# A change to a kernel

A Trainium2 kernel in raw Bass. Each change is traced through the code before it is run; then its result is given, and at the end why.

## The inputs

From the reference program:

~~~python
kernel_name = 'mk_gnn_preln_d2_gnn_r32_1f9c1e'
~~~

The reference program's inputs, by name, type and shape:

~~~text
x: float32 [3125, 64]
src: int32 [53125]
dst: int32 [53125]
edge_attr_16: float32 [53125, 16]
L0_gnn_Wk: float32 [4, 16, 16]
L0_gnn_Wq: float32 [4, 16, 16]
L0_gnn_Wv: float32 [4, 16, 16]
L0_gnn_wk1_w: float32 [16, 16]
L0_gnn_wk1_b: float32 [16]
L0_gnn_wk2_w: float32 [16, 16]
L0_gnn_wk2_b: float32 [16]
L0_gnn_wkl_w: float32 [16, 16]
L0_gnn_wkl_b: float32 [16]
L0_gnn_wv1_w: float32 [16, 16]
L0_gnn_wv1_b: float32 [16]
L0_gnn_wv2_w: float32 [16, 16]
L0_gnn_wv2_b: float32 [16]
L0_gnn_wvl_w: float32 [16, 16]
L0_gnn_wvl_b: float32 [16]
L0_gnn_cen_w: float32 [64, 64]
L0_gnn_cen_b: float32 [64]
L0_gnn_out_w: float32 [64, 64]
L0_gnn_out_b: float32 [64]
L0_gnn_ln_g: float32 [64]
L0_gnn_ln_b: float32 [64]
L1_gnn_fc_w: float32 [512, 64]
L1_gnn_attn_l: float32 [8, 64]
L1_gnn_attn_r: float32 [8, 64]
L1_gnn_gat_bias: float32 [512]
L1_gnn_bn1_gamma: float32 [512]
L1_gnn_bn1_beta: float32 [512]
L1_gnn_w1: float32 [1024, 512]
L1_gnn_b1: float32 [1024]
L1_gnn_w2: float32 [64, 1024]
L1_gnn_b2: float32 [64]
L1_gnn_bn2_gamma: float32 [64]
L1_gnn_bn2_beta: float32 [64]
~~~

## The kernel

This version passes the check below. Parts that the changes do not touch are left out, as marked.

~~~python
from contextlib import ExitStack
import numpy as np
import concourse.bass as bass
from concourse import mybir
F32 = mybir.dt.float32
BF16 = mybir.dt.bfloat16
F16 = mybir.dt.float16
I32 = mybir.dt.int32
ALU = mybir.AluOpType
ACT = mybir.ActivationFunctionType
AXX = mybir.AxisListType.X
PE = mybir.EngineType.PE
DVE = mybir.EngineType.DVE
SP = mybir.EngineType.SP
P = 128
B = 64
G = 4
GS = 8
BK = 16
WIN = 8
BIG = 3.0e38
def bc(ap, shape):
    return ap.to_broadcast(shape)
class Link:
    def __init__(self, eng, sem):
        self.eng, self.sem, self.base, self.n = eng, sem, 0, 0
    def __call__(self, ins):
        self.n += 1
        ins.then_inc(self.sem, 1)
        self.eng.wait_ge(self.sem, self.base + self.n)
    def loop(self, start, it, per):
        self.base, self.n = it * per + start, 0
def upto(it, par, k=1):
    return it * (2 * k) + k * (par + 1)
def tiles(it, par):
    return bass.ds(it * (2 * G) + par * G, G)
class Env:
    pass
# ... lines 39 to 44 stand in the diff
def banks(nc, st, name, shape):
    size = int(np.prod(shape[1:]))
    full = -(-size // BANK) * BANK
    t = st.enter_context(nc.psum_tensor(name, [P, full], F32))
    v = t[0:shape[0], 0:size]
    if len(shape) == 3:
        v = v.rearrange("p (a b) -> p a b", a=shape[1])
    return v
def masks(nc, E, sb, s_mask):
    E.ones = sb("ones", [P, P], F32)
    E.ident = sb("ident", [P, P], F32)
    E.identb = sb("identb", [P, P], BF16)
    E.identh = sb("identh", [P, P], F16)
    E.notafter = sb("notafter", [P, P], F16)
    E.fold = sb("fold", [P, 2, B], F16)
    E.twoI = sb("twoI", [B, 2, B], F32)
    E.lane_i = sb("lane_i", [P, 2], I32)
    E.lane = sb("lane", [P, 1], F32)
    E.iotab = sb("iotab", [P, B], BF16)
    E.after = sb("after", [P, P], F32)
    E.iota_i = sb("iota_i", [P, E.NPX], I32)
    E.iota = sb("iota", [P, E.NPX], F32)
def masks_pool(nc, pool, E, s_ones, s_mask):
    nc.gpsimd.memset(E.ones[:, :], 1.0).then_inc(s_ones, 1)
    pool.wait_ge(s_ones, 1)
    for out, cmp, way in ((E.ident, ALU.is_equal, 1), (E.after, ALU.is_gt, -1)):
        nc.gpsimd.affine_select(out=out[:, :], in_=E.ones[:, :], pattern=[[-way, P]], compare_op=cmp, fill=0.0,
                                base=0, channel_multiplier=way)
    nc.gpsimd.iota(E.lane_i[:, 0:1], pattern=[[0, 1]], base=0, channel_multiplier=1)
    nc.gpsimd.iota(E.iota_i[:, :], pattern=[[1, E.NPX]], base=0, channel_multiplier=0).then_inc(s_mask, 1)
# ... lines 75 to 79 left out
        self.ohT = sb(n + "_ohT", [P, 2, GS, P], F16)
        self.tab = sb(n + "_tab", [P, 2, GS + 1, B], F16)
        self.M = sb(n + "_M", [P, GS, P], F16)
        self.tmp = sb(n + "_tmp", [P, GS, B], F32)
# ... lines 84 to 100 left out
def nth(it, par, k=1):
    return it * 2 + par + k
def group(it, par, ahead=0):
    return bass.ds(it * (2 * GS) + (par + ahead) * GS, GS)
def onehot(nc, E, out, part, tile0, n=B):
    return nc.vector.tensor_tensor(out, bc(E.iota[:, None, 0:n], [P, G, n]),
                                   bc(part[:, bass.ds(tile0, G)][:, :, None], [P, G, n]), ALU.is_equal)
def rank_line_in(nc, sp, R, lines, it, par):
    sp.wait_ge(R.ohT_ready, nth(it, par, 1))
    sp.dma_start(R.line[:, par], bc(lines[:, group(it, par, 2), :], [P, GS, P])).then_inc(R.line_in[par], 16)
def rank_first_lines(nc, sp, R, lines):
    for par in (0, 1):
        sp.dma_start(R.line[:, par], bc(lines[:, par * GS:(par + 1) * GS, :], [P, GS, P])).then_inc(R.line_in[par], 16)
def rank_onehots(nc, E, R, keys, tiles_, par):
    nc.vector.tensor_tensor(R.ohhi[:, par], bc(E.iotab[:, None, None, :], [P, GS, 2, B]),
                            bc(keys[:, 0, tiles_][:, :, None, None], [P, GS, 2, B]), ALU.is_equal)
    nc.vector.tensor_tensor(R.ohlo[:, par], bc(E.iotab[:, None, :], [P, GS, B]),
                            bc(keys[:, 1, tiles_][:, :, None], [P, GS, B]), ALU.is_equal).then_inc(R.oh_ready, 1)
def rank_onehots_turned(nc, dve, E, R, par, loaded):
    dve.wait_ge(R.line_in[par], loaded)
    nc.vector.tensor_scalar(R.ohT[:, par], R.line[:, par], E.lane[:, 0:1], None, ALU.is_equal).then_inc(R.ohT_ready, 1)
def rank_tensor_counts(nc, R, par):
    for i in range(GS):
        nc.tensor.matmul(R.psP[par][:, i:, :], R.ohhi[:, par, i].rearrange("p k c -> p (k c)"),
                         bc(R.ohlo[:, par, i, None, :], [P, GS - i, B]), start=(i == 0), stop=False)
def rank_tensor_base(nc, E, R, par):
    nc.tensor.matmul(R.psP[par][:, :, :], E.fold[:, :, :].rearrange("p k c -> p (k c)"), bc(R.tab[:, 1 - par, GS, None, :], [P, GS, B]),
                     start=False, stop=True).then_inc(R.sums_ready, 1)
def rank_tensor_same(nc, E, R, par):
    for q in (0, GS // 2):
        nc.tensor.matmul(R.psE[:, q:q + GS // 2, :], E.identh[:, :], bc(E.notafter[:, None, :], [P, GS // 2, P]),
                         start=True, stop=False)
        for j in range(q, q + GS // 2):
            last = nc.tensor.matmul(R.psE[:, j, :], R.ohT[0:B, par, j, :], R.ohT[0:B, par, j, :], start=False,
                                    stop=(j == q + GS // 2 - 1))
    last.then_inc(R.same_ready, 1)
def rank_tensor_start(nc, pe, E, R, T0):
    nc.tensor.matmul(R.psP[1][:, GS - 1, :], E.twoI[:, :, :].rearrange("p k c -> p (k c)"), T0, start=True, stop=True).then_inc(R.sums_ready, 1)
    pe.wait_ge(R.oh_ready, 1)
    rank_tensor_counts(nc, R, 0)
    pe.wait_ge(R.tab_ready, 1)
# ... lines 142 to 148 stand in the diff
    rank_tensor_base(nc, E, R, 1 - par)
    pe.wait_ge(R.M_ready, nth(it, par, 1))
    pe.wait_ge(R.look_free, nth(it, par, 1))
    for j in range(GS):
        nc.tensor.matmul(R.psL[:, j, :], R.ohT[:, par, j, :], R.tab[:, par, j, :], start=(j == 0), stop=False)
# ... lines 154 to 159 stand in the diff
    act.wait_ge(R.sums_ready, 1)
    nc.scalar.activation(R.tab[:, 1, GS], R.psP[1][:, GS - 1, :], ACT.Copy).then_inc(R.high_ready, 1)
def rank_scalar_high(nc, act, R, par, sums):
    act.wait_ge(R.sums_ready, sums)
    nc.scalar.activation(R.tab[:, par, 1:], R.psP[par][:, :, :], ACT.Copy)
    nc.scalar.activation(R.tab[:, par, 0], R.tab[:, 1 - par, GS], ACT.Copy).then_inc(R.high_ready, 1)
# ... lines 166 to 172 left out
def rank_vector_start(nc, dve, E, R, keys):
    dve.sem_inc(R.look_free, 1)
    for par in (0, 1):
# ... lines 176 to 182 left out
def rank_rows(nc, dve, E, R, keys, link, it, par, NT, scattered, padoff=None):
    rank_rest(nc, dve, R, 1 - par, nth(it, par, 2 + 1))
    dve.wait_ge(R.look_ready, nth(it, par, 1))
    nc.vector.tensor_tensor(R.tmp[:, :, :], R.psL[:, :, :], R.ohlo[:, par], ALU.mult).then_inc(R.look_free, 1)
    dve.wait_ge(R.look_free, nth(it, par, 2))
    rank_onehots(nc, E, R, keys, group(it, par, 2), par)
    rank_onehots_turned(nc, dve, E, R, par, 16 * it + 32)
    link(nc.vector.tensor_reduce(R.posf[:, :], R.tmp[:, :, :], AXX, ALU.add))
    if padoff is not None:
        link(nc.vector.tensor_tensor(R.posi[:, 0], R.posf[:, :], padoff[:, group(it, par)], ALU.add))
    else:
        link(nc.vector.tensor_copy(R.posi[:, 0], R.posf[:, :]))
    link(nc.vector.tensor_scalar(R.posi[:, 1], R.posi[:, 0], 127, None, ALU.bitwise_and))
    link(nc.vector.tensor_scalar(R.posi[:, 2], R.posi[:, 0], 7, None, ALU.arith_shift_right))
    dve.wait_ge(scattered[par], 128 * it + 64)
    nc.vector.scalar_tensor_tensor(R.row[:, par], R.posi[:, 1], float(NT), R.posi[:, 2],
                                   ALU.mult, ALU.add).then_inc(R.row_ready, 1)
def lines_tensor(nc, E, part, ps):
    Q = part.shape[1] // 4
    for c in range(4):
        ins = nc.tensor.matmul(ps[0:Q, c * P:(c + 1) * P], part[:, c * Q:(c + 1) * Q], E.ident[:, :], start=True, stop=True)
# ... lines 204 to 206 left out
def onehot_twice(nc, E, out, part):
    return nc.vector.tensor_tensor(out, bc(E.iota[:, None, None, 0:B], [P, G, 2, B]),
                                   bc(part[:, :, None, None], [P, G, 2, B]), ALU.is_equal)
def look_up(nc, out, ohT, A, C, b):
    nc.tensor.matmul(out, ohT, A[:, bass.ds(b, 1), :], start=True, stop=False)
    return nc.tensor.matmul(out, ohT[0:B], C[:, bass.ds(b, 1), :], start=False, stop=True)
# ... lines 213 to 218 left out
def histogram_vector(nc, dve, E, H, hi, lo):
    def group(it, par):
        dve.wait_ge(H.counted, upto(it, par))
        for k, part in enumerate((hi, lo)):
            last = nc.vector.tensor_tensor(H.oh[:, par, k], bc(E.iota[:, None, 0:B], [P, G, B]),
                                           bc(part[:, tiles(it, par)][:, :, None], [P, G, B]), ALU.is_equal)
        last.then_inc(H.oh_ready, 1)
    with dve.Fori(0, H.n // (2 * G)) as it:
        for par in (0, 1):
# ... lines 228 to 231 left out
        for par in (0, 1):
# ... lines 233 to 240 left out
        self.oh = sb(n + "_hoh", [P, 2, 2, G, B], BF16)
        self.zero = sb(n + "_hzero", [P, B], BF16)
# ... lines 243 to 255 left out
def base_vector(nc, dve, E, H, link, T0, blk):
# ... lines 257 to 285 left out
        self.psT = ps("P_psT", [1, 2 * BANK], F32)
# ... lines 287 to 290 left out
def pairs_vector(nc, dve, E, H, Q, link):
    start = E.T0D[:, :].rearrange("p (q n) -> p q n", n=BK)
    count = H.c[:, 0].rearrange("p (q n) -> p q n", n=BK)
    first, last, n, end, sh, step = (Q.f[:, k] for k in (1, 2, 3, 4, 5, 6))
# ... lines 295 to 309 left out
    for q in range(4):
        ins = nc.vector.tensor_scalar(Q.M[:, q], E.iota[0:B, :], end[:, q:q + 1], None, ALU.is_ge)
# ... lines 312 to 315 left out
    psB, psT = (v.rearrange("p (a c) -> p a c", a=2)[:, :, 0:half] for v in (Q.psB, Q.psT))
    iota = E.iota[0:1, :].rearrange("p (a c) -> p a c", a=2)
# ... lines 318 to 329 left out
def pairs_tensor(nc, pe, E, H, Q):
# ... lines 331 to 335 left out
    for k in (0, 1):
        cut = slice(k * BANK, k * BANK + half)
        for q in range(4):
            M = Q.M[:, q, k * half:(k + 1) * half]
            nc.tensor.matmul(Q.psB[:, cut], E.ones[0:B, 0:1], M, start=(q == 0), stop=(q == 3))
        for q in range(4):
            M = Q.M[:, q, k * half:(k + 1) * half]
            ins = nc.tensor.matmul(Q.psT[:, cut], Q.f[:, 6, q:q + 1], M, start=(q == 0), stop=(q == 3))
    ins.then_inc(Q.list_ready, 1)
NC = 7
def load_nodes(sp, dst, x, N, sem):
    full = N // B
# ... lines 348 to 363 left out
def phase_nodes0(nc, E, a, sem):
    N, NB = E.N, E.NB
    CW = NC * B
    with ExitStack() as st:
        def tmp(name, shape, dt):
            return st.enter_context(nc.sbuf_tensor(name, shape, dt))
        def pst(name, shape, dt):
            return banks(nc, st, name, shape)
        TW = 2 * B + B + 4
# ... lines 373 to 380 left out
        rest = tmp("n0_rest", [P, NC, TW], F32)
        bd = tmp("n0_bd", [B, 4, B], F32)
        M = tmp("n0_M", [B, 68], F32)
# ... lines 384 to 386 left out
        psT = pst("n0_psT", [B, CW], F32)
        psKV = pst("n0_psKV", [P, 8, 2 * B], F32)
        psQ = pst("n0_psQ", [P, NC, 68], F32)
        s_in, s_x, s_zero, s_link, s_var, s_sd, s_w, s_wc, s_M, s_q = (
            sem("n0_" + n) for n in ("in", "x", "zero", "link", "var", "sd", "w", "wc", "M", "q"))
        s_h, s_hs, s_T, s_Tc, s_tab, s_t1, s_rest, s_t2, s_third = (
            sem("n0_" + n) for n in ("h", "hs", "T", "Tc", "tab", "t1", "rest", "t2", "third"))
        s_taken = sem("n0_taken")
        H, D = 4, 16
# ... lines 396 to 426 left out
                def transposed():
                    nc.vector.tensor_copy(hT2[:, :, :, :], bc(psT[:, :].rearrange("p (j c) -> p j c", c=B)[:, :, None, :],
                                                              [B, NC, 2, B])).then_inc(s_Tc, 1)
# ... lines 430 to 497 left out
def phase_sort_src(nc, E, sem):
    NT, EF = E.NT, E.EF
    with ExitStack() as st:
        def tmp(name, shape, dt):
            return st.enter_context(nc.sbuf_tensor(name, shape, dt))
        def pst(name, shape, dt):
            return banks(nc, st, name, shape)
        sd = tmp("sd", [P, NT, E.RD], F32)
        KL = tmp("KL", [P, 2, NT + 2 * GS], F32)
        hiS = tmp("hiS", [P, NT + 2 * GS], F32)
        keyS, loS = KL[:, 0], KL[:, 1]
        pad = tmp("pad", [P, NT], F32)
        keys = tmp("keysS", [P, 2, NT + 2 * GS], BF16)
        n = NT // (2 * GS)
        Q = (NT + 2 * GS) // 4
        with ExitStack() as st2:
# ... lines 514 to 517 left out
            s_sd, s_link, s_hi, s_flat, s_copied, s_lines = (
# ... lines 519 to 555 left out
        R = Rank(nc, tmp, pst, sem, "RS")
        lineD = tmp("lineD", [P, 2, GS, P], BF16)
        ohDT = tmp("ohDT", [P, 2, GS, P], BF16)
        pay = tmp("payS", [P, 2, GS, E.RS], F32)
        psKV = pst("psKV", [P, GS, 2 * B], F32)
        s_ohDT, s_kv, s_pay, s_key, s_link, s_taken, s_taken2 = (
            sem("es_" + k) for k in ("ohDT", "kv", "pay", "key", "link", "taken", "taken2"))
        s_lineD = [sem("es_lineD0"), sem("es_lineD1")]
        with nc.Block() as block:
            @block.sync
            def _(sp):
                def lines(tiles_, par):
                    sp.dma_start(lineD[:, par], bc(E.line_dst[:, tiles_, :], [P, GS, P])).then_inc(s_lineD[par], 16)
                rank_first_lines(nc, sp, R, E.line_src)
                for par in (0, 1):
                    lines(slice(par * GS, (par + 1) * GS), par)
                with sp.Fori(0, n) as it:
                    for par in (0, 1):
                        rank_line_in(nc, sp, R, E.line_src, it, par)
                        sp.wait_ge(s_ohDT, nth(it, par, 1))
                        lines(group(it, par, 2), par)
                for par in (0, 1):
                    sp.wait_ge(R.line_in[par], 16 * n + 16)
                    sp.wait_ge(s_lineD[par], 16 * n + 16)
            @block.tensor
            def _(pe):
                rank_tensor_start(nc, pe, E, R, E.T0S[:, :])
# ... lines 583 to 599 stand in the diff
                rank_scalar_high(nc, act, R, 0, 2)
# ... lines 601 to 610 stand in the diff
                link = Link(dve, s_link)
                dve.sem_inc(s_pay, 1)
                def turned(par, loaded):
                    dve.wait_ge(s_lineD[par], loaded)
                    nc.vector.tensor_scalar(ohDT[:, par], lineD[:, par], E.lane[:, 0:1], None, ALU.is_equal).then_inc(s_ohDT, 1)
                rank_vector_start(nc, dve, E, R, keys)
                turned(0, 16)
                turned(1, 16)
# ... lines 619 to 625 stand in the diff
                            last = nc.vector.tensor_tensor(
                                pay[:, par, :, k * B:(k + 1) * B].rearrange("p t (h j) -> p t h j", h=4),
                                psKV[:, :, k * B:(k + 1) * B].rearrange("p t (h j) -> p t h j", h=4),
# ... lines 629 to 635 stand in the diff
                limit = pool.to_reg(P * NT - 1)
                with pool.Fori(0, n) as it:
                    for par in (0, 1):
                        pool.wait_ge(R.row_ready, nth(it, par, 1))
                        pool.wait_ge(s_key, nth(it, par, 1))
                        pool.wait_ge(s_pay, nth(it, par, 2))
                        pool.sem_inc(s_taken2, 1)
                        for j in range(GS):
                            nc.gpsimd.indirect_dma_start(
                                out=E.ss_rows, out_offset=bass.IndirectOffsetOnAxis(ap=R.row[:, par, j:j + 1], axis=0),
                                in_=pay[:, par, j, :], in_offset=None,
                                bounds_check=limit, oob_is_err=False).then_inc(E.scatS[par], 16)
                for par in (0, 1):
                    pool.wait_ge(E.scatS[par], 128 * n + 64)
U = 4
FAR = 1.0e30
def phase_logits0(nc, E, sem):
    NT, RS, H = E.NT, E.RS, 4
    with ExitStack() as st:
        def tmp(name, shape, dt):
# ... lines 656 to 751 stand in the diff
    with ExitStack() as st:
        def tmp(name, shape, dt=F32):
            return st.enter_context(nc.sbuf_tensor(n + name, shape, dt))
        def pst(name, shape):
            return banks(nc, st, n + name, shape)
        X = tmp("X", [Q, 4, H, P])
# ... lines 758 to 773 left out
        s_X, s_Xc, s_link, s_ends, s_E, s_carry, s_C, s_M, s_Mt, s_sub, s_exp = (
# ... lines 775 to 777 left out
        with nc.Block() as block:
# ... lines 779 to 813 left out
            def _(dve):
# ... lines 815 to 839 left out
                first, final = ends[:, 2], ends[:, 3]
# ... lines 841 to 858 left out
                link(nc.vector.tensor_scalar(Rup[:, :, :], Rup[:, :, :], FAR, -FAR, ALU.mult, ALU.add))
                link(nc.vector.tensor_scalar(Rdown[:, :, :], Rdown[:, :, :], FAR, -FAR, ALU.mult, ALU.add))
# ... lines 861 to 869 left out
                    v = lg[:, c * Q:(c + 1) * Q, 4 * k:4 * k + 4]
                    nc.vector.tensor_tensor(v, v, psMt[i % 2].rearrange("p (h q) -> p q h", h=4), ALU.subtract).then_inc(s_sub, 1)
            @block.scalar
            def _(act):
                act.wait_ge(s_sub, 4 * HX)
# ... lines 875 to 958 stand in the diff
    return v.rearrange("(c p) -> p c", p=p)
def phase_nodes1(nc, E, a, sem):
    N, NB = E.N, E.NB
    CW = NC * B
    H = 4
    H1 = 8
    with ExitStack() as st:
        def tmp(name, shape, dt=F32):
            return st.enter_context(nc.sbuf_tensor("n1_" + name, shape, dt))
        def pst(name, shape):
            return banks(nc, st, "n1_" + name, shape)
# ... lines 970 to 975 left out
        rows = tmp("rows", [1, 2, B])
# ... lines 977 to 992 left out
        psT = pst("psT", [B, CW])
        psA = pst("psA", [B, 2 * H1])
# ... lines 995 to 1003 left out
        with nc.Block() as block:
# ... lines 1005 to 1025 left out
            def _(pool):
                nc.gpsimd.memset(sel[:, :], 0.0).then_inc(s_zero, 1)
                pool.wait_ge(s_zero, 1)
                nc.gpsimd.affine_select(out=sel[:, :].rearrange("p (h j) -> p h j", h=H),
                                        in_=sel[:, :].rearrange("p (h j) -> p h j", h=H),
                                        pattern=[[-1, H], [0, B // H]], compare_op=ALU.not_equal, fill=1.0,
                                        base=-B, channel_multiplier=1).then_inc(s_zero, 1)
# ... lines 1033 to 1165 left out
def phase_gather1(nc, E, sem):
    NT, H, W = E.NT, 8, E.RH
    with ExitStack() as st:
        def tmp(name, shape, dt=F32):
            return st.enter_context(nc.sbuf_tensor("g1_" + name, shape, dt))
        g = tmp("g", [P, 2, G, W])
        idx = tmp("idx", [P, 2, G], I32)
        oh = tmp("oh", [P, 2, G, B])
        ohT = tmp("ohT", [B, 2, G, P])
        sum_ = tmp("sum", [P, G, H])
        psT = banks(nc, st, "g1_psT", [B, G, P])
# ... lines 1177 to 1179 left out
        s_oh, s_T, s_ohT, s_r, s_lg, s_link, s_free, s_taken, s_taken2 = (
# ... lines 1181 to 1183 left out
        with nc.Block() as block:
# ... lines 1185 to 1211 left out
            def _(pe):
                with pe.Fori(0, n) as it:
                    blocks = blocks_of(nc, PE, E.blkD, it, E.NB)
# ... lines 1215 to 1240 left out
                def onehots(tile0, par):
                    sl = bass.ds(tile0, G)
                    nc.vector.tensor_copy(idx[:, par], E.srcI[:, sl])
                    nc.vector.tensor_tensor(oh[:, par], bc(E.iota[:, None, 0:B], [P, G, B]),
                                            bc(E.loD[:, sl][:, :, None], [P, G, B]), ALU.is_equal).then_inc(s_oh, 1)
# ... lines 1246 to 1262 left out
    _, v = nc.values_load_multi_w_load_instructions(
        v, engines=[engine], min_val=0, max_val=most,
        skip_runtime_bounds_check_because="pairs_vector cuts them off at the last tile and bucket")
    return v
def phase_sum1(nc, E, sem):
    NT, H, W, V = E.NT, 8, E.RH, B + 1
# ... lines 1269 to 1271 left out
        def tmp(name, shape, dt=F32):
            return st.enter_context(nc.sbuf_tensor("a1_" + name, shape, dt))
        rows = E.rows1
        val = tmp("val", [P, UW, WIN, P])
        nodes_i = tmp("nodes_i", [P, BK * (E.NK + 1)], I32)
        nodes = tmp("nodes", [P, BK * (E.NK + 1)])
        zero = tmp("zero", [1, 4 * P], BF16)
        psA = [banks(nc, st, f"a1_ps{u}", [P, WIN, P]) for u in range(UW)]
        s_in = [sem(f"a1_in{u}") for u in range(UW)]
        s_val, s_sum, s_acc, s_zero, s_nodes, s_link = (
            sem("a1_" + k) for k in ("val", "sum", "acc", "zero", "nodes", "link"))
# ... lines 1283 to 1317 left out
                def values(window, u):
                    ts = pair_values(nc, DVE, E.pair_t[0:1, bass.ds(window, 1)].rearrange("p w j -> p (w j)"), NT - 1)
                    bs = pair_values(nc, DVE, E.pair_b[0:1, bass.ds(window, 1)].rearrange("p w j -> p (w j)"), E.NK)
                    dve.wait_ge(s_sum, window + 1)
                    for j in range(WIN):
                        t, b = ts[j], bs[j]
                        last = nc.vector.scalar_tensor_tensor(
                            val[:, u, j].rearrange("p (n h) -> p n h", h=H),
                            bc(nodes[:, bass.ds(b * BK, BK)][:, :, None], [P, BK, H]),
                            E.keyD[:, bass.ds(t, 1)],
                            bc(E.lg1[:, bass.ds(t, 1), :], [P, BK, H]), ALU.is_equal, ALU.mult)
                    last.then_inc(s_val, 1)
# ... lines 1330 to 1346 left out
    N, NB = E.N, E.NB
# ... lines 1348 to 1351 left out
        def tmp(name, shape, dt=F32):
            return st.enter_context(nc.sbuf_tensor("d_" + name, shape, dt))
        def pst(name, shape):
            return banks(nc, st, "d_" + name, shape)
# ... lines 1356 to 1451 left out
                def transposed(c):
                    pe.wait_ge(s_rec, c + 1)
                    for g in range(4):
                        pe.wait_ge(s_rbc, c * 4 + g + 1)
                        for k in range(KG):
                            for s in (0, 1):
                                last = nc.tensor.matmul(ps[2 + g % 2][s * B:(s + 1) * B, k * B:(k + 1) * B],
                                                        E.acc1[:, c * KC + g * KG + k, 0:B], byhead[:, s],
                                                        start=True, stop=True)
                        last.then_inc(s_Rb, 1)
# ... lines 1462 to 1584 left out
    N, NT, NT0 = E.N, E.NT, E.NT0
    with ExitStack() as st:
        def tmp(name, shape, dt):
            return st.enter_context(nc.sbuf_tensor(name, shape, dt))
        def pst(name, shape, dt):
            return banks(nc, st, name, shape)
        H = Hist(nc, tmp, pst, sem, "D", NT0)
        HS = Hist(nc, tmp, pst, sem, "S", NT0)
        Q = Pairs(nc, E, tmp, pst, sem)
        hiS = tmp("hiS0", [P, NT0], F32)
        loS = tmp("loS0_", [P, NT0], F32)
# ... lines 1596 to 1598 left out
        s_ones, s_mask, s_fill, s_in, s_dve, s_low = (sem(n) for n in
                                                      ("s_ones", "s_mask", "s_fill", "s_in", "s_dve", "s_low"))
        s_hz, s_w, s_attr = sem("s_hz"), sem("s_w"), sem("s_attr")
        full = P - 1
        last = E.E - full * NT0
# ... lines 1604 to 1680 left out
        def tmp(name, shape):
            return st.enter_context(nc.sbuf_tensor("e_" + name, shape, F32))
        U = tmp("U", [P, NT0 // G * P])
        at = tmp("at", [P, 2, NG * G * EF])
        atT = tmp("atT", [G * EF, 2, CW])
        ssp = tmp("ssp", [P, 2, CW])
        psT = [banks(nc, st, f"e_psT{k}", [G * EF, CW]) for k in (0, 1)]
        psN = [banks(nc, st, f"e_psN{k}", [P, CW]) for k in (0, 1)]
        psW = [banks(nc, st, f"e_psW{k}", [P, CW]) for k in (0, 1)]
        s_at, s_T, s_Tc, s_N, s_Nc, s_abs, s_exp, s_ln, s_ssp, s_W, s_Wc, s_b, s_link, s_taken = (
            sem("e_" + k) for k in ("at", "T", "Tc", "N", "Nc", "abs", "exp", "ln", "ssp", "W", "Wc", "b", "link", "taken"))
# ... lines 1692 to 1694 left out
        cuts = (slice(0, half * CW), slice(half * CW, n * CW))
        def two(it, par, k=0):
# ... lines 1697 to 1704 left out
                def transposed(par):
                    pe.sem_inc(s_taken, 1)
                    for q in range(NG):
                        last = nc.tensor.matmul(psT[par][:, q * P:(q + 1) * P], at[:, par, q * G * EF:(q + 1) * G * EF],
                                                E.ident[:, :], start=True, stop=True)
                    last.then_inc(s_T, 1)
# ... lines 1711 to 1787 left out
def phase_sort_dst(nc, E, sem):
    NT, NT0 = E.NT, E.NT0
    W = 2 * E.EF
    with ExitStack() as st:
        def tmp(name, shape, dt):
            return st.enter_context(nc.sbuf_tensor(name, shape, dt))
        def pst(name, shape, dt):
            return banks(nc, st, name, shape)
        n = NT0 // (2 * GS)
        Q = (NT0 + 2 * GS) // 4
        keys = tmp("keysD", [P, 2, NT0 + 2 * GS], BF16)
# ... lines 1799 to 1817 left out
        R = Rank(nc, tmp, pst, sem, "RD")
        pay = tmp("payD", [P, 2, GS, E.RD], F32)
        s_link, s_pay, s_taken = sem("s_linkD"), sem("s_payD"), sem("s_takenD")
# ... lines 1821 to 1872 left out
def build(nc, a, out, dbg=None):
    E = Env()
    E.N, E.E, E.EF = a["x"].shape[0], a["src"].shape[0], a["edge_attr_16"].shape[1]
    E.NB = -(-E.N // B)
    per = 2 * G * P
    E.NT0 = -(-E.E // per) * 2 * G
    most = (E.NT0 * P + E.NB * (P - 1)) // P
    E.NT = -(-most // (4 * G)) * 4 * G
    E.RD = 2 + 2 * E.EF
    E.RS = 2 * B + 2
    E.RH = B + 1 + 8
    E.NK = E.NB * (B // BK)
    E.NW = -(-(E.NT0 + E.NK) // (3 * WIN)) * 3
    E.NPX = (E.NW + 1) * WIN
    sdt = nc.dram_tensor("by_dst", (P, E.NT * E.RD), F32, kind="Internal").ap()
    E.sd = sdt
    sst = nc.dram_tensor("by_src", (P, E.NT * E.RS), F32, kind="Internal").ap()
    E.ss = sst
    E.ss_rows = sst.rearrange("p (t f) -> (p t) f", f=E.RS)
    E.line_edge, E.line_src, E.line_dst = (
        nc.dram_tensor(name, (1, t + 2 * GS, P), BF16, kind="Internal").ap()
        for name, t in (("line_edge", E.NT0), ("line_src", E.NT), ("line_dst", E.NT)))
    E.table1 = nc.dram_tensor("table1", (E.NB * B, E.RH), F32, kind="Internal").ap()
    E.hg = nc.dram_tensor("by_dst_h", (P, E.NT * E.RH), F32, kind="Internal").ap()
    E.sd_rows = sdt.rearrange("p (t f) -> (p t) f", f=E.RD)
    with ExitStack() as top:
        def sb(name, shape, dt):
            return top.enter_context(nc.sbuf_tensor(name, shape, dt))
        taken = []
        def sem(name):
            taken.append(nc.alloc_semaphore(name))
            return taken[-1]
        masks(nc, E, sb, None)
        E.T0D = sb("T0D", [B, B], F32)
        E.blkD = sb("blkD", [1, E.NT], I32)
        E.T0S = sb("T0S", [B, B], F32)
        E.blkS = sb("blkS", [1, E.NT], I32)
        E.loD = sb("loD", [P, E.NT + 2 * GS], F32)
        E.keyD = sb("keyD", [P, E.NT], F32)
        E.pair_t0 = sb("pair_t0", [1, E.NW + 1], I32)
        E.pair_b0 = sb("pair_b0", [1, E.NW + 1], I32)
        E.pair_t = sb("pair_t", [1, E.NW + 1, WIN], I32)
        E.pair_b = sb("pair_b", [1, E.NW + 1, WIN], I32)
        E.pair_at = sb("pair_at", [1, E.NW + 1, 2, WIN], I32)
        E.srcI = sb("srcI", [P, E.NT + G], I32)
        E.x1 = sb("x1", [B, E.NB, B], F32)
        E.ertab = sb("ertab", [B, E.NB, 8], F32)
        E.scatD = [sem("scatD0"), sem("scatD1")]
        E.scatS = [sem("scatS0"), sem("scatS1")]
        def hand_over():
            nc.clear_and_free_semaphores(taken)
            taken.clear()
            nc.all_engine_barrier()
        def stack(st):
            return lambda name, shape, dt: st.enter_context(nc.sbuf_tensor(name, shape, dt))
# ... lines 1928 to 1943 left out
        with ExitStack() as first:
# ... lines 1945 to 1947 left out
            E.qA = sb1("qA", [P, E.NB, B + 4], BF16)
            E.qC = sb1("qC", [B, E.NB, B + 4], BF16)
            with ExitStack() as st:
                E.kvA = stack(st)("kvA", [P, E.NB, 2 * B], BF16)
                E.kvC = stack(st)("kvC", [B, E.NB, 2 * B], BF16)
                phase_nodes0(nc, E, a, sem)
                phase_sort_src(nc, E, sem)
            hand_over()
            E.acc0 = sb1("acc0", [B + 4, E.NB * B], F32)
            with ExitStack() as st:
                sb2 = stack(st)
                E.lg0 = sb2("lg0", [P, E.NT + 2 * G, 4], F32)
# ... lines 1960 to 1966 stand in the diff
        with ExitStack() as second:
            sb1 = stack(second)
            E.rows1 = sb1("rows1", [P, 3, WIN, E.RH], F32)
            E.acc1 = sb1("acc1", [P, E.NK + WIN, B + 1], F32)
            with ExitStack() as st:
                E.lg1 = stack(st)("lg1", [P, E.NT + G, 8], F32)
                phase_gather1(nc, E, sem)
                phase_softmax(nc, E, sem, "m1_", E.lg1, E.keyD, 8, E.acc1[:, :, :])
# ... lines 1975 to 1993 left out
~~~

## The check

Each version is built for the chip and then run in the instruction-level simulator with its race detector on. The run must end, and the outputs must be finite and agree with the reference within bounds. A version can fail by a data race, a semaphore race, a deadlock, NaN or inf, wrong values, a read of memory that it has not written, or a refusal by the build. The simulator fills memory that was never written with NaN and refuses most reads of bytes that still belong to an earlier tile.

## Change 1, to the kernel above

~~~diff
--- before.py
+++ after.py
@@ -39,6 +39,11 @@
 def blocks_of(nc, engine, blk, it, NB, groups=2):
     _, v = nc.values_load_multi_w_load_instructions(
         blk[0:1, bass.ds(it * (groups * G), groups * G)], engines=[engine], min_val=0, max_val=NB - 1,
+        skip_runtime_bounds_check_because="base_vector cuts them off at the last block")
+    return v
+def eight_blocks(nc, engine, blk, g, NB):
+    _, v = nc.values_load_multi_w_load_instructions(
+        blk[0:1, bass.ds(g * GS, GS)], engines=[engine], min_val=0, max_val=NB - 1,
         skip_runtime_bounds_check_because="base_vector cuts them off at the last block")
     return v
 BANK = 512
@@ -142,7 +147,7 @@
     rank_tensor_base(nc, E, R, 0)
     pe.wait_ge(R.ohT_ready, 1)
     rank_tensor_same(nc, E, R, 0)
-def rank_tensor_group(nc, pe, E, R, it, par):
+def rank_tensor_group(nc, pe, E, R, it, par, between=None):
     pe.wait_ge(R.oh_ready, nth(it, par, 2))
     rank_tensor_counts(nc, R, 1 - par)
     pe.wait_ge(R.tab_ready, nth(it, par, 2))
@@ -154,6 +159,8 @@
     for j in range(GS):
         last = nc.tensor.matmul(R.psL[:, j, :], R.M[:, j, :], R.ohlo[:, par, j, :], start=False, stop=(j == GS - 1))
     last.then_inc(R.look_ready, 1)
+    if between is not None:
+        between()
     pe.wait_ge(R.ohT_ready, nth(it, par, 2))
     rank_tensor_same(nc, E, R, 1 - par)
 def rank_scalar_start(nc, act, R):
@@ -583,17 +590,17 @@
                 with pe.Fori(0, n) as it:
                     blocks = blocks_of(nc, PE, E.blkD, it, E.NB, 4)
                     for par in (0, 1):
-                        pe.wait_ge(s_ohDT, nth(it, par, 1))
-                        pe.wait_ge(s_pay, nth(it, par, 1))
-                        pe.sem_inc(s_taken, 1)
-                        for j in range(GS):
-                            nc.tensor.matmul(psKV[:, j], ohDT[:, par, j], E.kvA[:, bass.ds(blocks[par * GS + j], 1), :],
-                                             start=(j % 4 == 0), stop=False)
-                        for j in range(GS):
-                            last = nc.tensor.matmul(psKV[:, j], ohDT[0:B, par, j],
-                                                    E.kvC[:, bass.ds(blocks[par * GS + j], 1), :], start=False, stop=(j % 4 == 3))
-                        last.then_inc(s_kv, 1)
-                        rank_tensor_group(nc, pe, E, R, it, par)
+                        def tables():
+                            pe.wait_ge(s_ohDT, nth(it, par, 1))
+                            pe.wait_ge(s_pay, nth(it, par, 1))
+                            for j in range(GS):
+                                nc.tensor.matmul(psKV[:, j], ohDT[:, par, j], E.kvA[:, bass.ds(blocks[par * GS + j], 1), :],
+                                                 start=(j % 4 == 0), stop=False)
+                            for j in range(GS):
+                                last = nc.tensor.matmul(psKV[:, j], ohDT[0:B, par, j],
+                                                        E.kvC[:, bass.ds(blocks[par * GS + j], 1), :], start=False, stop=(j % 4 == 3))
+                            last.then_inc(s_kv, 1)
+                        rank_tensor_group(nc, pe, E, R, it, par, tables)
             @block.scalar
             def _(act):
                 rank_scalar_start(nc, act, R)
@@ -601,10 +608,10 @@
                 rank_scalar_same(nc, act, R, 1)
                 with act.Fori(0, n) as it:
                     for par in (0, 1):
+                        rank_scalar_high(nc, act, R, 1 - par, nth(it, par, 3))
                         act.wait_ge(E.scatS[par], 128 * it + 64)
                         nc.scalar.activation(pay[:, par, :, 2 * B:], KL[:, :, group(it, par)].rearrange("p k t -> p t k"),
                                              ACT.Copy).then_inc(s_key, 1)
-                        rank_scalar_high(nc, act, R, 1 - par, nth(it, par, 3))
                         rank_scalar_same(nc, act, R, nth(it, par, 2))
             @block.vector
             def _(dve):
@@ -619,7 +626,7 @@
                 with dve.Fori(0, n) as it:
                     link.loop(0, it, 2 * RANK_LINKS)
                     for par in (0, 1):
-                        dve.wait_ge(E.scatS[par], 128 * it + 64)
+                        rank_rows(nc, dve, E, R, keys, link, it, par, NT, E.scatS, pad)
                         dve.wait_ge(s_kv, nth(it, par, 1))
                         for k in (0, 1):
                             w = sd[:, group(it, par), 2 + k * EF:2 + (k + 1) * EF]
@@ -629,7 +636,6 @@
                                 bc(w[:, :, None, :], [P, GS, 4, EF]), ALU.mult)
                         last.then_inc(s_pay, 1)
                         turned(par, 16 * it + 32)
-                        rank_rows(nc, dve, E, R, keys, link, it, par, NT, E.scatS, pad)
                     assert link.n == 2 * RANK_LINKS, link.n
             @block.gpsimd
             def _(pool):
@@ -656,96 +662,109 @@
             return st.enter_context(nc.sbuf_tensor(name, shape, dt))
         def pst(name, shape):
             return banks(nc, st, name, shape)
-        rows = tmp("l0_rows", [P, U, G, RS], F32)
-        oh = tmp("l0_oh", [P, 2, G, 2, B], BF16)
-        ohT = tmp("l0_ohT", [P, 2, G, P], BF16)
-        prod = tmp("l0_prod", [P, 2, G, B], F32)
-        dot = tmp("l0_dot", [P, 2, G, H], F32)
-        psT = pst("l0_psT", [P, G, P])
-        psQ = [pst(f"l0_psQ{k}", [P, G, B + H]) for k in (0, 1)]
+        rows = tmp("l0_rows", [P, U, GS, RS], F32)
+        oh = tmp("l0_oh", [P, 2, GS, 2, B], BF16)
+        ohT = tmp("l0_ohT", [P, 2, GS, P], BF16)
+        prod = tmp("l0_prod", [P, 2, GS, B], F32)
+        dot = tmp("l0_dot", [P, 2, GS, H], F32)
+        psT = pst("l0_psT", [P, GS, P])
+        psQ = [pst(f"l0_psQ{k}", [P, GS, P]) for k in (0, 1)]
         s_in = [sem(f"l0_in{u}") for u in range(U)]
-        s_used, s_keys, s_oh, s_T, s_ohT, s_q, s_link, s_taken = (
-            sem("l0_" + k) for k in ("used", "keys", "oh", "T", "ohT", "q", "link", "taken"))
-        n = NT // (U * G)
-        assert NT % (U * G) == 0
+        s_used, s_keys, s_oh, s_T, s_ohT, s_q, s_link = (
+            sem("l0_" + k) for k in ("used", "keys", "oh", "T", "ohT", "q", "link"))
+        n, rest = divmod(NT // GS, U)
         ss = E.ss.rearrange("p (t f) -> p t f", f=RS)
-        def group(it, u):
-            return bass.ds(it * (U * G) + u * G, G)
+        def at(it, u):
+            return bass.ds(it * (U * GS) + u * GS, GS)
         with nc.Block() as block:
             @block.sync
             def _(sp):
+                def load(it, u):
+                    sp.wait_ge(s_used, it * U + u + 1)
+                    sp.wait_ge(s_keys, it * U + u + 1)
+                    sp.dma_start(rows[:, u], ss[:, at(it, u), :]).then_inc(s_in[u], 16)
                 with sp.Fori(0, n) as it:
                     for u in range(U):
-                        sp.wait_ge(s_used, it * U + u + 1)
-                        sp.wait_ge(s_keys, it * U + u + 1)
-                        sp.dma_start(rows[:, u], ss[:, group(it, u), :]).then_inc(s_in[u], 16)
-                sp.wait_ge(s_used, U * (n - 1) + 1 + U)
-                sp.wait_ge(s_keys, U * (n - 1) + 1 + U)
-                sp.dma_start(rows[:, 0], ss[:, 0:G, :]).then_inc(s_in[0], 16)
-                sp.wait_ge(s_used, U * (n - 1) + 2 + U)
-                sp.wait_ge(s_keys, U * (n - 1) + 2 + U)
-                sp.dma_start(rows[:, 1], ss[:, G:2 * G, :]).then_inc(s_in[1], 16)
+                        load(it, u)
+                for u in range(rest):
+                    load(n, u)
                 for u in range(U):
-                    sp.wait_ge(s_in[u], 16 * n + 16 * (u < 2))
+                    sp.wait_ge(s_in[u], 16 * (n + (u < rest)))
             @block.tensor
             def _(pe):
-                def transposed(par):
-                    for j in range(G):
+                def turned(par):
+                    for j in range(GS):
                         last = twice(nc, psT[:, j], oh[:, par, j], E)
                     last.then_inc(s_T, 1)
+                def queries(it, u, blocks, final):
+                    par, g1 = u % 2, it * U + u + 1
+                    if not final:
+                        pe.wait_ge(s_oh, g1 + 1)
+                        pe.wait_ge(s_ohT, g1)
+                        turned(1 - par)
+                    pe.wait_ge(s_ohT, g1)
+                    pe.wait_ge(s_used, g1 + U - 2)
+                    for j in range(GS):
+                        nc.tensor.matmul(psQ[par][:, j, 0:B + H], ohT[:, par, j], E.qA[:, bass.ds(blocks[j], 1), :],
+                                         start=(j % 4 == 0), stop=False)
+                    for j in range(GS):
+                        last = nc.tensor.matmul(psQ[par][:, j, 0:B + H], ohT[0:B, par, j], E.qC[:, bass.ds(blocks[j], 1), :],
+                                                start=False, stop=(j % 4 == 3))
+                    last.then_inc(s_q, 1)
                 pe.sem_inc(s_q, 2)
                 pe.wait_ge(s_oh, 1)
-                transposed(0)
+                turned(0)
                 with pe.Fori(0, n) as it:
-                    blocks = blocks_of(nc, PE, E.blkS, it, E.NB, U)
                     for u in range(U):
-                        par, g1 = u % 2, it * U + u + 1
-                        pe.wait_ge(s_oh, g1 + 1)
-                        pe.wait_ge(s_ohT, g1)
-                        transposed(1 - par)
-                        pe.wait_ge(s_used, g1 + U - 2)
-                        pe.sem_inc(s_taken, 1)
-                        for j in range(G):
-                            b = blocks[u * G + j]
-                            last = look_up(nc, psQ[par][:, j], ohT[:, par, j], E.qA, E.qC, b)
-                        last.then_inc(s_q, 1)
+                        queries(it, u, eight_blocks(nc, PE, E.blkS, it * U + u, E.NB), False)
+                for u in range(rest):
+                    queries(n, u, eight_blocks(nc, PE, E.blkS, n * U + u, E.NB), u == rest - 1)
             @block.scalar
             def _(act):
+                def copies(it, u):
+                    par, g1 = u % 2, it * U + u + 1
+                    act.wait_ge(s_T, g1)
+                    act.wait_ge(s_q, g1)
+                    nc.scalar.activation(ohT[:, par], psT[:, :, :], ACT.Copy).then_inc(s_ohT, 1)
+                    act.wait_ge(s_in[u], 16 * it + 16)
+                    nc.scalar.activation(E.keyS[:, at(it, u)], rows[:, u, :, 2 * B], ACT.Copy)
+                    nc.scalar.activation(E.loS[:, at(it, u)], rows[:, u, :, 2 * B + 1], ACT.Copy).then_inc(s_keys, 1)
                 act.sem_inc(s_keys, U)
                 with act.Fori(0, n) as it:
                     for u in range(U):
-                        par, g1 = u % 2, it * U + u + 1
-                        act.wait_ge(s_T, g1)
-                        act.wait_ge(s_q, g1)
-                        nc.scalar.activation(ohT[:, par], psT[:, :, :], ACT.Copy).then_inc(s_ohT, 1)
-                        act.wait_ge(s_in[u], 16 * it + 16)
-                        nc.scalar.activation(E.keyS[:, group(it, u)], rows[:, u, :, 2 * B], ACT.Copy)
-                        nc.scalar.activation(E.loS[:, group(it, u)], rows[:, u, :, 2 * B + 1], ACT.Copy).then_inc(s_keys, 1)
+                        copies(it, u)
+                for u in range(rest):
+                    copies(n, u)
             @block.vector
             def _(dve):
                 link = Link(dve, s_link)
-                def onehots(u, par):
-                    onehot_twice(nc, E, oh[:, par], rows[:, u, :, 2 * B + 1]).then_inc(s_oh, 1)
+                def onehots(it, u):
+                    dve.wait_ge(s_in[u], 16 * it + 16)
+                    nc.vector.tensor_tensor(oh[:, u % 2], bc(E.iotab[:, None, None, :], [P, GS, 2, B]),
+                                            bc(rows[:, u, :, 2 * B + 1][:, :, None, None], [P, GS, 2, B]),
+                                            ALU.is_equal).then_inc(s_oh, 1)
+                def logits(it, u, ahead):
+                    par, g1 = u % 2, it * U + u + 1
+                    if ahead:
+                        dve.wait_ge(s_T, g1)
+                        onehots(it + (u + 2) // U, (u + 2) % U)
+                    dve.wait_ge(s_q, g1 + 2)
+                    link(nc.vector.tensor_tensor(prod[:, par], rows[:, u, :, 0:B], psQ[par][:, :, 0:B], ALU.mult))
+                    link(nc.vector.tensor_reduce(dot[:, par], prod[:, par].rearrange("p t (h j) -> p t h j", h=H),
+                                                 AXX, ALU.add))
+                    nc.vector.tensor_tensor(E.lg0[:, at(it, u), :], dot[:, par], psQ[par][:, :, B:B + H],
+                                            ALU.add).then_inc(s_used, 1)
                 dve.sem_inc(s_used, U)
-                nc.vector.memset(E.loS[:, NT:], -1.0)
-                link(nc.vector.memset(E.lg0[:, NT:], 0.0))
                 for u in (0, 1):
-                    dve.wait_ge(s_in[u], 16)
-                    onehots(u, u)
-                dve.wait_ge(s_T, 1)
+                    onehots(0, u)
                 with dve.Fori(0, n) as it:
-                    link.loop(1, it, 2 * U)
+                    link.loop(0, it, 2 * U)
                     for u in range(U):
-                        par, g1 = u % 2, it * U + u + 1
-                        dve.wait_ge(s_in[(u + 2) % U], 16 * it + 16 * (1 + (u + 2) // U))
-                        onehots((u + 2) % U, par)
-                        dve.wait_ge(s_q, g1 + 2)
-                        link(nc.vector.tensor_tensor(prod[:, par], rows[:, u, :, 0:B], psQ[par][:, :, 0:B], ALU.mult))
-                        link(nc.vector.tensor_reduce(dot[:, par], prod[:, par].rearrange("p t (h j) -> p t h j", h=H),
-                                                     AXX, ALU.add))
-                        nc.vector.tensor_tensor(E.lg0[:, group(it, u), :], dot[:, par], psQ[par][:, :, B:],
-                                                ALU.add).then_inc(s_used, 1)
+                        logits(it, u, True)
                     assert link.n == 2 * U, link.n
+                link.loop(0, n, 2 * U)
+                for u in range(rest):
+                    logits(n, u, False)
 def phase_softmax(nc, E, sem, n, lg, key, H, sums):
     NT = E.NT
     Q = NT // 4
@@ -875,84 +894,82 @@
                 nc.scalar.activation(lg[:, 0:NT, :], lg[:, 0:NT, :], ACT.Exp)
             @block.gpsimd
             def _(pool):
-                nc.gpsimd.memset(sums, 0.0)
+                if sums is not None:
+                    nc.gpsimd.memset(sums, 0.0)
 def phase_sum0(nc, E, sem):
-    NT, RS, H = E.NT, E.RS, 4
+    NT, RS, H, NB = E.NT, E.RS, 4, E.NB
     V = B + H
     with ExitStack() as st:
         def tmp(name, shape, dt):
             return st.enter_context(nc.sbuf_tensor(name, shape, dt))
-        rows = tmp("a0_rows", [P, U, G, RS], F32)
-        oh = tmp("a0_oh", [P, 2, G, B], F32)
-        val = tmp("a0_val", [P, 2, G, V], F32)
-        psA = [banks(nc, st, f"a0_ps{k}", [V, G, B]) for k in (0, 1)]
+        rows = tmp("a0_rows", [P, U, GS, RS], F32)
+        oh = tmp("a0_oh", [P, 2, GS, B], F32)
+        val = tmp("a0_val", [P, 2, GS, V], F32)
+        zero = tmp("a0_zero", [1, BANK], BF16)
+        full = -(-NB * B // BANK)
+        psA = banks(nc, st, "a0_ps", [V, full * BANK])
         s_in = [sem(f"a0_in{u}") for u in range(U)]
-        s_link, s_val, s_sum, s_acc = (sem("a0_" + k) for k in ("link", "val", "sum", "acc"))
-        n = NT // (U * G)
+        s_val, s_sum, s_zero, s_all = (sem("a0_" + k) for k in ("val", "sum", "zero", "all"))
+        n, rest = divmod(NT // GS, U)
         ss = E.ss.rearrange("p (t f) -> p t f", f=RS)
         with nc.Block() as block:
             @block.sync
             def _(sp):
+                def load(it, u):
+                    sp.wait_ge(s_val, it * U + u + 1)
+                    sp.dma_start(rows[:, u], ss[:, bass.ds(it * (U * GS) + u * GS, GS), :]).then_inc(s_in[u], 16)
                 with sp.Fori(0, n) as it:
                     for u in range(U):
-                        sp.wait_ge(s_val, it * U + u + 1)
-                        sp.dma_start(rows[:, u], ss[:, bass.ds(it * (U * G) + u * G, G), :]).then_inc(s_in[u], 16)
-                sp.wait_ge(s_val, U * (n - 1) + 1 + U)
-                sp.dma_start(rows[:, 0], ss[:, 0:G, :]).then_inc(s_in[0], 16)
-                sp.wait_ge(s_val, U * (n - 1) + 2 + U)
-                sp.dma_start(rows[:, 1], ss[:, G:2 * G, :]).then_inc(s_in[1], 16)
+                        load(it, u)
+                for u in range(rest):
+                    load(n, u)
                 for u in range(U):
-                    sp.wait_ge(s_in[u], 16 * n + 16 * (u < 2))
+                    sp.wait_ge(s_in[u], 16 * (n + (u < rest)))
             @block.tensor
             def _(pe):
+                def sums(it, u):
+                    blocks = eight_blocks(nc, PE, E.blkS, it * U + u, NB)
+                    pe.wait_ge(s_val, it * U + u + 1 + U)
+                    for j in range(GS):
+                        last = nc.tensor.matmul(psA[:, bass.ds(blocks[j] * B, B)], val[:, u % 2, j], oh[:, u % 2, j],
+                                                start=False, stop=False)
+                    last.then_inc(s_sum, 1)
+                pe.wait_ge(s_zero, 1)
+                for k in range(full):
+                    nc.tensor.matmul(psA[:, k * BANK:(k + 1) * BANK], zero[:, 0:V], zero[:, :], start=True, stop=False)
+                pe.sem_inc(s_sum, 2)
                 with pe.Fori(0, n) as it:
                     for u in range(U):
-                        par, g1 = u % 2, it * U + u + 1
-                        pe.wait_ge(s_val, g1 + U)
-                        pe.wait_ge(s_acc, g1)
-                        for j in range(G):
-                            last = nc.tensor.matmul(psA[par][:, j], val[:, par, j], oh[:, par, j], start=True, stop=True)
-                        last.then_inc(s_sum, 1)
+                        sums(it, u)
+                for u in range(rest):
+                    sums(n, u)
+                for k in range(full):
+                    last = nc.tensor.matmul(psA[:, k * BANK:k * BANK + 1], zero[:, 0:V], zero[:, 0:1], start=False, stop=True)
+                last.then_inc(s_all, 1)
             @block.vector
             def _(dve):
-                link = Link(dve, s_link)
+                def values(it, u):
+                    sl = bass.ds(it * (U * GS) + u * GS, GS)
+                    dve.wait_ge(s_sum, it * U + u + 1)
+                    nc.vector.tensor_tensor(oh[:, u % 2], bc(E.iota[:, None, 0:B], [P, GS, B]),
+                                            bc(E.loS[:, sl][:, :, None], [P, GS, B]), ALU.is_equal)
+                    nc.vector.tensor_copy(val[:, u % 2, :, B:], E.lg0[:, sl, :])
+                    dve.wait_ge(s_in[u], 16 * it + 16)
+                    nc.vector.tensor_tensor(val[:, u % 2, :, 0:B].rearrange("p t (h j) -> p t h j", h=H),
+                                            rows[:, u, :, B:2 * B].rearrange("p t (h j) -> p t h j", h=H),
+                                            bc(E.lg0[:, sl, :][:, :, :, None], [P, GS, H, B // H]),
+                                            ALU.mult).then_inc(s_val, 1)
                 dve.sem_inc(s_val, U)
-                dve.sem_inc(s_acc, 2)
-                def values(tile0, u, par, loaded):
-                    sl = bass.ds(tile0, G)
-                    onehot(nc, E, oh[:, par], E.loS, tile0)
-                    yield
-                    nc.vector.tensor_copy(val[:, par, :, B:], E.lg0[:, sl, :])
-                    yield
-                    dve.wait_ge(s_in[u], loaded)
-                    nc.vector.tensor_tensor(val[:, par, :, 0:B].rearrange("p t (h j) -> p t h j", h=H),
-                                            rows[:, u, :, B:2 * B].rearrange("p t (h j) -> p t h j", h=H),
-                                            bc(E.lg0[:, sl, :][:, :, :, None], [P, G, H, B // H]),
-                                            ALU.mult).then_inc(s_val, 1)
-                    yield
-                for u in (0, 1):
-                    for _ in values(u * G, u, u, 16):
-                        pass
+                nc.vector.memset(zero[:, :], 0.0).then_inc(s_zero, 1)
                 with dve.Fori(0, n) as it:
-                    blocks = blocks_of(nc, DVE, E.blkS, it, E.NB, U)
-                    link.loop(0, it, U * (G - 1))
                     for u in range(U):
-                        par, g1 = u % 2, it * U + u + 1
-                        ahead = values(it * (U * G) + (u + 2) * G, (u + 2) % U, par, 16 * it + 16 * (1 + (u + 2) // U))
-                        dve.wait_ge(s_sum, g1)
-                        for j in range(G):
-                            b = blocks[u * G + j]
-                            a = E.acc0[:, bass.ds(b * B, B)]
-                            ins = nc.vector.tensor_tensor(a, a, psA[par][:, j], ALU.add)
-                            if j < G - 1:
-                                link.n += 1
-                                ins.then_inc(s_link, 1)
-                                next(ahead)
-                                dve.wait_ge(s_link, link.base + link.n)
-                            else:
-                                ins.then_inc(s_acc, 1)
-                        dve.wait_ge(s_acc, g1 + 2)
-                    assert link.n == U * (G - 1)
+                        values(it, u)
+                for u in range(rest):
+                    values(n, u)
+                dve.wait_ge(s_all, 1)
+                for k in range(full):
+                    cut = slice(k * BANK, min((k + 1) * BANK, NB * B))
+                    nc.vector.tensor_copy(E.acc0[:, cut], psA[:, cut])
 def row(v):
     return v.rearrange("(p c) -> p c", p=1)
 def col(v, p):
@@ -1960,7 +1977,7 @@
                 E.loS = sb2("loS0", [P, E.NT + 2 * G], F32)
                 E.keyS = sb2("keyS0", [P, E.NT + 2 * G], F32)
                 phase_logits0(nc, E, sem)
-                phase_softmax(nc, E, sem, "m0_", E.lg0, E.keyS, 4, E.acc0[:, :])
+                phase_softmax(nc, E, sem, "m0_", E.lg0, E.keyS, 4, None)
                 phase_sum0(nc, E, sem)
             phase_nodes1(nc, E, a, sem)
         hand_over()
~~~

### Trace

1. The hunks in order.
   - `eight_blocks`: new, reads 8 block numbers from `blk`.
   - `rank_tensor_group`: new argument `between`, called after `look_ready` and before `rank_tensor_same`.
   - phase_sort_src, PE: the psKV work moves into `tables`; the `s_taken` increment goes.
   - phase_sort_src, ACT: `rank_scalar_high` now precedes the copy into `pay`.
   - phase_sort_src, DVE: `rank_rows` precedes the payload product; the separate `scatS` wait goes.
   - phase_logits0: groups of GS=8, psT 2 banks, psQ 2x2 banks, `n, rest` with a tail, semaphore counts changed, tail memsets removed.
   - phase_softmax: the memset of `sums` becomes optional.
   - phase_sum0: accumulation moves into psA of `full` banks with register-addressed outputs; new `zero`, `s_zero`, `s_all`.
   - build: passes None for `sums`.

2. Sort, pay buffer. Let g = 2it+par. Is `pay[:, par]` overwritten while group g-2 is scattering? The removed wait was `E.scatS[par] >= 128*it+64`. `rank_rows` contains `dve.wait_ge(scattered[par], 128 * it + 64)` with the same semaphore, before `R.row` is written, and the product follows it on DVE. ACT keeps its own wait before its columns. The buffer stays protected.

3. Sort, cycle check at g=0. PE runs counts, base and look, raises `look_ready`, then `tables` waits s_ohDT>=1 (first `turned(0,16)`) and s_pay>=1 (initial increment). DVE needs look_ready 1 in `rank_rows`, already raised, then s_kv 1 from `tables`. At a middle g, `tables` waits s_pay>=g+1, the product of g-1, which needs s_kv of g-1, earlier on PE. PE's look at g needs look_free g+1, from rows(g-1). The scatter of g-2 needs row, key and pay of g-2, all earlier in their engines' programs. ACT's high(g) needs the base matmul, ahead of `tables`. No cycle appears in the printed lines; `rank_rest` and `rank_scalar_same` have left-out parts, but their program positions relative to look and same are preserved.

4. Sort, reuse. `turned(par, ...)` overwrites ohDT[par] after DVE waited for s_kv of g, so the reads have finished. psKV is rewritten only after s_pay g+1. The matmul carries the increment; the Trainium skill says in its TensorE page that matmuls complete in program order, so the last one covers the sixteen. The Pool queue still waits row_ready, s_key and s_pay, in any order of production. The deleted `s_taken` increments have no printed waiter.

5. Logits, counts, with g1 = g+1.
   - PE turns group 0 (s_T=1), and group g+1 after s_oh>=g+2 and s_ohT>=g+1. The single psT has been copied out by then.
   - ACT overwrites ohT[par] after s_q>=g+1; with 2 initial increments that means g-1 finished queries, so query g-2 is done.
   - PE overwrites psQ[par] after s_used>=g1+2 = g+3; with 4 initial, that is g-1 logits, so g-2 is done.
   - DVE overwrites oh[par] for g+2 after s_T>=g+1, so turning g is finished.
   - DVE reads psQ after s_q>=g+3, which is query g complete.

   All reuse distances match.

6. Logits, loads. Load of group h waits s_used and s_keys >= h+1, so h-3 completions of each and group h-4 released. DVE at g wants load g+2, hence logits and keys of groups up to g-2. Both are obtainable: DVE has finished g-1, and ACT's copies(g-2) depend on earlier PE work. At g=0 loads 0 to 3 go out on the initial 4. No stall there.

7. Logits, last groups. NT is a multiple of 16, so NT//8 is even and `rest` is 0 or 2. With rest=2 there are 4n+2 groups: one-hots are 2 + 4n, turns are 1 + (4n+1), `final` holds only for the last query, and the in-loop look-ahead ends at group 4n+1, which SP loads. s_in[0], s_in[1] end at 16(n+1), the others at 16n. The counts close.

8. Could rest be 0? Then the last trip's `logits(it, u, True)` at u=2 waits s_in[0]>=16n+16 with no such load, and the run hangs. NT depends on N and E. The form `u == rest - 1` and `logits(n, u, False)` only make sense for a positive tail; a multiple of 32 would need no tail at all. So rest=2 is likely but not proved.

9. Logits, PSUM. psT takes 1024 fp32 = 2 banks, psQ 4 banks: 6 of 8. Each `psQ[par][:, j, 0:68]` starts at 128j, so four outputs sit in one bank. start at j=0 and 4 clears the bank's bits; j=1..3 find bits clear and overwrite, then the qC pass adds. That is the idiom the Trainium skill's PSUM page allows, with disjoint columns. DVE reads only columns 0:68, all written. `E.iotab` is used by the earlier sort phase, so it is filled. Its BF16 with the fp32 column in one compare is legal, each stream being converted.

10. Link. The prologue makes no link calls now, so `link.loop(0, it, 2*U)` matches: 8 per trip, and the tail starts at base 8n and waits 8n+1 onward. Correct.

11. Tails removed. `E.loS[:, NT:]` and `E.lg0[:, NT:]` are no longer written. Who reads them? `values(it, u)` in sum0 covers only groups below NT//8, with no look-ahead beyond, and the softmax's printed Exp uses `lg[:, 0:NT, :]`. No printed reader remains.

12. Sum0, PSUM. The high one-hots have B=64 values, so NB<=64 and full<=8 banks. A block's output is 64 columns at a multiple of 64, so it never crosses a bank of 512. The zero matmuls, K=1 and M=68, cover every column of every bank with start=True; later fp32 matmuls have start=False and add. Two blocks in one bank never clear each other, since no later start occurs. The closing matmul adds zero to column 0 of each bank.

13. Sum0, order. `zero` is memset by DVE with s_zero, PE waits 1. `values(g)` waits s_sum>=g+1: 2 initial, so sums g-2 finished before oh/val[par] are rewritten. PE waits s_val>=g+5, that is values(g) complete; VectorE is strict FIFO, so the two unsignalled writes precede it. Loads wait s_val>=g+1, so values g-4 done. PE's early `sem_inc(s_sum, 2)` guards only SBUF buffers, not psA, so its firing before the zero matmuls end is harmless.

14. Does DVE's copy meet PE in a bank? It waits s_all, raised by PE's last matmul, and the copies cover columns 0 to NB*64, rows 0:68. acc0 is `[B+4, NB*B]`, so it is wholly written and the dropped memset is not missed.

15. Space. l0 rows are 4*8*130*4 = 16640 bytes, oh, ohT and prod 4096 each, dot 256: about 29 KiB. sum0 is about 26 KiB. With acc0 at most 16 KiB and qA/qC at most 17 KiB this stays below the sort phase, which holds sd, kvA and kvC beside qA/qC. Register use on PE is 8 live values at a time, against 16 in the passing blocks_of.

16. Weighing. Every handshake closes. The riskiest new access is the register-addressed accumulation into psA, closed by the zero matmuls with start=True over each bank and by `dve.wait_ge(s_all, 1)`. The residual doubt is a hang if NT is a multiple of 32, and builder treatment of the dynamic PSUM output. The forecast is that it passes.

Verdict before the run: it passes the check (chance of passing: 80 in 100).

### Result

The version passed the check. It also gave the right result on a Trainium2 chip.

## Why change 1 passed

A near version failed with a data race:

~~~text
RaceCondition: Single-core race (core 0)
WRITE(a0_rows) without proper synchronization with prior op READ(a0_rows) which is DVE instruction #2300, but this WRITE is only synchronized with DVE instructions through #2297. The current op is SDMA packets on HWDGE queue of SP (qSPDynamicHW) engines 0,1,2,3,4,5,6,7,8,9,10,11,12,13,14,15 (#304 on engine 0).
Prior Instruction I-4029 : DVE TensorTensor wait:S[a0_in0]>=R[DVE_tmp_4026] out=[dt.float32@a0_val_set:[[1088, 128], [68, 8], [1, 64]]] in=[dt.float32@a0_rows_set+64:[[4160, 128], [130, 8], [1, 64]], dt.float32@lg0_set:R[DVE_tmp_4022][[1888, 128], [1, 32], [0, 16]]] op=AluOpType.mult  update:S[a0_val]++1
[cut]
~~~

From that version to this one:

~~~diff
--- before.py
+++ after.py
@@ -910,5 +910,5 @@
         psA = banks(nc, st, "a0_ps", [V, full * BANK])
         s_in = [sem(f"a0_in{u}") for u in range(U)]
-        s_val, s_used, s_sum, s_zero, s_all = (sem("a0_" + k) for k in ("val", "used", "sum", "zero", "all"))
+        s_val, s_sum, s_zero, s_all = (sem("a0_" + k) for k in ("val", "sum", "zero", "all"))
         n, rest = divmod(NT // GS, U)
         ss = E.ss.rearrange("p (t f) -> p t f", f=RS)
@@ -917,5 +917,5 @@
             def _(sp):
                 def load(it, u):
-                    sp.wait_ge(s_used, it * U + u + 1)
+                    sp.wait_ge(s_val, it * U + u + 1)
                     sp.dma_start(rows[:, u], ss[:, bass.ds(it * (U * GS) + u * GS, GS), :]).then_inc(s_in[u], 16)
                 with sp.Fori(0, n) as it:
@@ -930,5 +930,5 @@
                 def sums(it, u):
                     blocks = eight_blocks(nc, PE, E.blkS, it * U + u, NB)
-                    pe.wait_ge(s_val, it * U + u + 1)
+                    pe.wait_ge(s_val, it * U + u + 1 + U)
                     for j in range(GS):
                         last = nc.tensor.matmul(psA[:, bass.ds(blocks[j] * B, B)], val[:, u % 2, j], oh[:, u % 2, j],
@@ -960,6 +960,5 @@
                                             bc(E.lg0[:, sl, :][:, :, :, None], [P, GS, H, B // H]),
                                             ALU.mult).then_inc(s_val, 1)
-                    dve.sem_inc(s_used, 1)
-                dve.sem_inc(s_used, U)
+                dve.sem_inc(s_val, U)
                 nc.vector.memset(zero[:, :], 0.0).then_inc(s_zero, 1)
                 with dve.Fori(0, n) as it:
~~~

The easiest place to break is the reuse of a `rows` slot in `phase_sum0`. The DMA for group g overwrites the slot that `values` of group g-4 reads. SP waits `sp.wait_ge(s_val, it * U + u + 1)`. With `dve.sem_inc(s_val, U)` giving 4 first, g+1 means g-3 completed products, groups 0 to g-4. The increment sits on the reading instruction: `ALU.mult).then_inc(s_val, 1)`.

The near version waited on `s_used`, raised by a separate `dve.sem_inc(s_used, 1)` after the product. The Trainium skill's PSUM page gives the rule: a sequencer-only increment waits for prior instructions to be dispatched, not completed, while an increment attached to the engine instruction fires on completion. The message agrees. The DMA write was ordered only through DVE #2297, while the `a0_rows` read, I-4029, is #2300 and updates only `a0_val`.

With the initial U now in `s_val`, PE's wait had to become `it * U + u + 1 + U`: g+5 minus 4 is g+1 products, so group g is complete.

The separate increments that remain are initial credits. `pe.sem_inc(s_sum, 2)` admits only the first writes of `oh` and `val`. The psA banks are cleared by the `start=True` matmuls ahead of the sums on PE, and the final copy waits `s_all`.

The trace in hindsight. The forecast was right. Step 13 decided it: loads at g+1 with 4 initial leave groups up to g-4 done, and PE at g+5 has g+1 products. It did not single out that a separate `sem_inc` right behind the product does not cover its read, which is what the near version shows. Step 8's doubt closes: the message prints a partition stride of 1888 for `lg0_set`; 1888/4 - 8 gives NT=464, hence 58 groups, n=14, rest=2 (the diff between the versions leaves NT alone). The pass also settles that the builder takes the register-addressed psA output. Step 9 inferred that `E.iotab` is filled from its use in the sort; the fill is in left-out lines. Step 3 leaned on left-out parts of `rank_rest` and `rank_scalar_same`, and step 15 compared space without a full sum.

To carry over. When a change regroups a ring of DMA-loaded slots, check that the semaphore which frees a slot is raised by the last reading engine instruction or a later engine instruction of the same engine, and not by a separate `sem_inc` behind it without a wait or an explicit drain between, then recount every wait on that semaphore with its initial credit.
